# A change to a kernel

A Trainium2 kernel in raw Bass. Each change is traced through the code before it is run; then its result is given, and at the end why.

## The inputs

From the reference program:

~~~python
kernel_name = 'mk_prb_d1_jaxref_r4_a31bfd'
_drawn_inputs = setup_inputs
def setup_inputs(seed: int=0):
    np.random.seed(seed)
    _w = jnp.asarray
    def _L0_attn_setup():
        import jax, jax.numpy as jnp
        import numpy as np
        import math
        B, L, D_MODEL = (2, 512, 256)
        NUM_HEADS = 16
        FEATURE_DIM = 16
        HEAD_DIM = D_MODEL // NUM_HEADS
        EPS = 1e-12
        def taylor_exp(x):
            d = x.shape[-1]
            r2 = math.sqrt(2.0)
            rd = math.sqrt(d)
            rrd = math.sqrt(rd)
            x2 = (x[..., :, None] * x[..., None, :]).reshape(*x.shape[:-1], d * d) / r2
            ones = jnp.ones_like(x[..., :1])
            return jnp.concatenate([ones, x / rrd, x2 / rd], axis=-1)
        key = jax.random.key(seed)
        k0, k1, k2, k3, k4 = jax.random.split(key, 5)
        hidden_states = jax.random.normal(k0, (B, L, D_MODEL), dtype=jnp.float32)
        s = 1.0 / math.sqrt(D_MODEL)
        Wq = jax.random.normal(k1, (FEATURE_DIM * NUM_HEADS, D_MODEL), dtype=jnp.float32) * s
        Wk = jax.random.normal(k2, (FEATURE_DIM * NUM_HEADS, D_MODEL), dtype=jnp.float32) * s
        Wv = jax.random.normal(k3, (NUM_HEADS * HEAD_DIM, D_MODEL), dtype=jnp.float32) * s
        Wo = jax.random.normal(k4, (D_MODEL, NUM_HEADS * HEAD_DIM), dtype=jnp.float32) * s
        return {'hidden_states': hidden_states, 'Wq': Wq, 'Wk': Wk, 'Wv': Wv, 'Wo': Wo}
    _L0_attn_in = _L0_attn_setup()
    def _L0_ffn_setup():
        import jax, jax.numpy as jnp
        import numpy as np
        E = 8
        TOP_K = 2
        DIM = 256
        HID = 512
        key = jax.random.key(seed)
        k1, k2, k3, k4, k5 = jax.random.split(key, 5)
        s = 0.02
        x = jax.random.normal(k1, (2, 512, DIM), dtype=jnp.float32)
        Wg = jax.random.normal(k2, (DIM, E), dtype=jnp.float32) * s
        W1 = jax.random.normal(k3, (E, DIM, HID), dtype=jnp.float32) * s
        W2 = jax.random.normal(k4, (E, DIM, HID), dtype=jnp.float32) * s
        W3 = jax.random.normal(k5, (E, HID, DIM), dtype=jnp.float32) * s
        return {'x': x, 'Wg': Wg, 'W1': W1, 'W2': W2, 'W3': W3}
    _L0_ffn_in = _L0_ffn_setup()
    _d = {'L0_attn_hidden_states': _L0_attn_in['hidden_states'], 'L0_attn_Wq': _L0_attn_in['Wq'], 'L0_attn_Wk': _L0_attn_in['Wk'], 'L0_attn_Wv': _L0_attn_in['Wv'], 'L0_attn_Wo': _L0_attn_in['Wo'], 'L0_ffn_Wg': _L0_ffn_in['Wg'], 'L0_ffn_W1': _L0_ffn_in['W1'], 'L0_ffn_W2': _L0_ffn_in['W2'], 'L0_ffn_W3': _L0_ffn_in['W3']}
    _x0 = _d['L0_attn_hidden_states']
    _d['L0_attn_hidden_states'] = jax.random.normal(jax.random.fold_in(jax.random.key(seed), 1), (8, 512, 256), dtype=_x0.dtype)
    del _x0
    return _d
def setup_inputs(seed=0):
    import zlib
    import numpy as np
    out = dict(_drawn_inputs(seed))
    spreads = {}
    factors = {'L0_ffn_Wg': 3.884, 'L0_ffn_W1': 3.387, 'L0_ffn_W2': 3.356, 'L0_ffn_W3': 3.354}
    for name, (base, spread) in spreads.items():
        noise = np.random.default_rng([zlib.crc32(name.encode()), seed]).standard_normal(out[name].shape)
        drawn = base * np.exp(spread * noise) if base else spread * noise
        out[name] = jnp.asarray(drawn.astype(out[name].dtype))
    for name, factor in factors.items():
        out[name] = (out[name] * factor).astype(out[name].dtype)
    return out
~~~

## The kernel

This version passes the check below. Parts that the changes do not touch are left out, as marked.

~~~python
from contextlib import ExitStack
import concourse.bass as bass
from concourse import mybir
P = 128
NTOK = 4096
D = 256
NB = NTOK // P
NBATCH = 8
NE = 8
HID = 512
H = 16
NT = 2 * NB + NE - 1
NEG = -3.0e38
HA = 17
GR = 4
XW = D + NE + 8
VW = D + NE
PAIRS = 2 * NTOK // NBATCH
SPARE = 2 * NTOK
LAST = NBATCH - 1
NQ = 4 * NBATCH
UNITS = 11
W12_BY_POOL = (12, 14)
W12_WITH = {(1, 0): 0, (1, 2): 1, (2, 0): 2, (2, 2): 3, (3, 0): 4, (3, 2): 5, (4, 0): 6, (4, 2): 7, (6, 2): 8,
            (7, 2): 9, (7, 3): 10}
F32 = mybir.dt.float32
BF16 = mybir.dt.bfloat16
F32R = mybir.dt.float32r
I32 = mybir.dt.int32
U32 = mybir.dt.uint32
ALU = mybir.AluOpType
ACT = mybir.ActivationFunctionType
AX = mybir.AxisListType
PARTS = ((0, 0), (0, 1), (1, 0))
def slot_a(n):
    return [("v", 0, i) for i in range(4)] + [("C", 0, 0)] if n == 0 else []
def slot_b(n):
    b, qd = divmod(n, 4)
    steps = [("T", b, 0)] if qd == 0 else []
    if n:
        steps.append(("t", (n - 1) // 4, (n - 1) % 4))
    if qd == 0:
        steps.append(("c", b, 2))
    elif qd == 1:
        steps += [("x", b + 1, 0), ("x", b + 1, 1)] if b < LAST else []
    elif qd == 2:
        steps += [("c", b + 1, 0)] if b < LAST else []
    else:
        steps.append(("y", b, 0))
        steps += [("c", b + 1, 1)] if b < LAST else []
    return steps
def slot_c(n):
    b, qd = divmod(n, 4)
    if qd == 0:
        return ([("y", b - 1, 1)] if b else []) + [("c", b, 3)] + ([("r", 0, 0)] if b == 0 else [])
    if qd == 1:
        return ([("o", b - 1, 0)] if b else []) + ([("v", b + 1, 0), ("v", b + 1, 1)] if b < LAST else [])
    if qd == 2:
        return ([("v", b + 1, 2), ("v", b + 1, 3)] if b < LAST else [("G", 0, 0)]) + ([("o", b - 1, 1)] if b else [])
    return [("C", b + 1, 0), ("r", b + 1, 0)] if b < LAST else []
def sends_with(n):
    b, qd = divmod(n, 4)
    if b == 0:
        return (b, 4 * qd - 4, 4 * qd) if qd in (1, 2) else None
    return (b, 4 * qd, 4 * qd + 4) if qd < 2 else None
FIRST = (("x", 0, 0), ("x", 0, 1), ("c", 0, 0), ("c", 0, 1))
END = (("t", LAST, 3), ("y", LAST, 1), ("o", LAST, 0), ("o", LAST, 1))
def misc_uses():
    table, used = {}, [0, 0, 0]
    steps = list(FIRST)
    for n in range(NQ):
        steps += slot_a(n) + slot_b(n) + slot_c(n)
    for i, key in enumerate(steps + list(END)):
        used[i % 3] += 1
        table[key] = (i % 3, used[i % 3])
    return table, used
def pool_units(n):
    return sum(1 for u in W12_BY_POOL if u < n)
def build(nc, x, wqk, wv, wo, w12, w3, out):
    with ExitStack() as ctx:
        s = {}
        def signals(*names):
            for n in names:
                s[n] = ctx.enter_context(nc.semaphore(n))
        org = -(-nc.sbuf_base // 64) * 64
        room = (nc.sbuf_usable_end - org) // 32 * 8
        class Region:
            def __init__(self, lo, hi):
                self.at, self.hi = lo, hi
            def take(self, name, words, dt=F32, shape=None):
                lo, self.at = self.at, self.at + -(-words // 8) * 8
                assert self.at <= self.hi, (name, self.at, self.hi)
                n = words * 2 if dt == BF16 else words
                t = nc.alloc_sbuf_tensor_at(name, [P, n], dt, offset=org + 4 * lo)[:, :]
                if shape is None:
                    return t
                dims = "abcdef"[:len(shape)]
                return t.rearrange(f"p ({' '.join(dims)}) -> p {' '.join(dims)}", **dict(zip(dims, shape)))
        keep = Region(0, 344)
        ident = keep.take("ident", P)
        glist = keep.take("glist", 72, I32)
        texp = keep.take("texp", 72, I32)
        km = keep.take("km", 2)
        pidx = keep.take("pidx", 2, I32)
        pf = keep.take("pf", 2)
        warm = keep.take("warm", 1)
        A0 = room - 49152
        B0, D0, E0 = A0 + 8192, A0 + 16384, A0 + 32768
        W3h = Region(A0, B0).take("w3h", 8192, F32R, (NE * 4, D))
        W3l = Region(B0, D0).take("w3l", 8192, F32R, (NE * 4, D))
        W3r = Region(B0, D0).take("w3r", 8192, F32, (NE * 4, D))
        W12h = Region(D0, E0).take("w12h", 16384, F32R, (NE * 4, HID))
        W12l = Region(E0, room).take("w12l", 16384, F32R, (NE * 4, HID))
        W12r = Region(E0, room).take("w12r", 16384, F32, (NE * 4, HID))
        banks = ctx.enter_context(nc.psum_tensor("banks", [P, 8, 512], F32))
        rm = Region(344, A0)
        xg = rm.take("xg", GR * XW, F32, (GR, XW))
        xgh = rm.take("xgh", 256, F32R, (2, P))
        xgl = rm.take("xgl", 256, F32R, (2, P))
        hs = rm.take("hs", 512)
# ... lines 121 to 127 left out
        CT = rq.take("CT", 16, F32, (4, 4))
# ... lines 129 to 132 left out
        cum = rq.take("cum", 72, F32, (NE + 1, NE))
        gap = rq.take("gap", 64, F32, (NBATCH, NE))
        cb = rq.take("cb", NE)
        off = rq.take("off", NE)
        sel = rq.take("sel", 64, F32, (NBATCH, NE))
        cumt = rq.take("cumt", NE)
        gapt = rq.take("gapt", NE)
        rown = rq.take("rown", P)
        lists = rq.take("lists", P)
        def w3_hi(n, e):
            return Region(A0 + 1024 * n, A0 + 1024 * e)
        def w3_lo(n, e):
            return Region(B0 + 1024 * n, B0 + 1024 * e)
        def w12_hi(n):
            return Region(D0 + 1024 * n, D0 + 1024 * n + 1024)
        def w12_lo(n):
            return Region(E0 + 1024 * n, E0 + 1024 * n + 1024)
        Qs = [w3_hi(2 * g, 2 * g + 2).take(f"Qs{g}", 512) for g in range(2)]
        T0 = [w3_lo(2 * u, 2 * u + 2).take(f"T0{u}", 2048, F32, (4, 512)) for u in range(2)]
# ... lines 152 to 161 left out
        gt8 = rr.take("gt8", 64, F32, (NE, NE))
        step8 = rr.take("step8", 64, F32, (NBATCH, NE))
        iota = rr.take("iota", P)
        i128 = rr.take("i128", 32)
        ge8 = rr.take("ge8", 64, F32, (NE, NE))
        L = rr.take("L", 32, F32, (4, NE))
# ... lines 168 to 208 left out
        xs_d = nc.dram_tensor("xs_scr", (SPARE + P, XW), F32, kind="Internal").ap()
        xin = x.rearrange("(b i p) c -> b p i c", i=4, p=P)
        ores = out[0:NTOK, :].rearrange("(b i p) c -> b p i c", i=4, p=P)
        signals("c_ones", "c_id", "c_z", "c_cs0", "c_below", "c_one", "c_onesb", "c_trib", "c_iota", "c_ids", "c_p",
                "c_km", "c_b4", "d_z", "d_wqk", "d_wv", "d_wo", *(f"d_xc{i}" for i in range(4)),
                *(f"d_x{i}" for i in range(4)), "d_xs0", "d_xs1", *(f"d_o{i}" for i in range(4)),
                *(f"d_w{i}" for i in range(16)), *(f"d_t{i}" for i in range(NE)),
                "v_bn", "v_ag", "v_nt", "v_id", "c_pad", "v_xn", "p_x", "a_xh", "a_wa", "v_wa", "p_qk", "p_v",
                "p_s", "a_s", "g_mk", "p_av", "v_yw", "p_c", "p_ct", "p_t", "v_rd", "v_yn", "p_y", "a_yt", "p_o",
                "m0", "m1", "m2", "a_wh", "v_wl", "g_wl", "a_th", "v_tl",
                "v_rt", "v_M", "p_rk", "v_d", "a_ex", "v_slots", "v_te", "v_cw", "v_spare", "v_li", "p_gl", *(f"d_g{i}" for i in range(GR)), "p_gt", "a_gt", "v_gt", "p_h", "p_g",
                "a_si", "v_mu", "p_st", "a_st", "v_st", "p_yo", "v_yo", "d_sc")
        MISC, USED = misc_uses()
        def done(e, *key):
            m, n = MISC[key]
            e.wait_ge(s[f"m{m}"], n)
        def release(i, *key):
            i.then_inc(s[f"m{MISC[key][0]}"], 1)
        def bank(*key):
            return banks[:, 5 + MISC[key][0], :]
        def bb(ap, n=NB):
            return ap.unsqueeze(2).to_broadcast([P, n, NE])
        def be(ap, n=NB):
            return ap.unsqueeze(1).to_broadcast([P, n, NE])
        def unit(n):
            return slice(2 * n, 2 * n + 2)
        def rows(n):
            return slice(4 * n, 4 * n + 4)
        def x_landed(e, b):
            e.wait_ge(s[f"d_x{b % 4}"], 16 * (b // 4 + (b % 4 != 0)))
        def out_sent(e, b):
            e.wait_ge(s[f"d_o{b % 4}"], 32 * (b // 4 + 1))
        def sync_program(e):
# ... lines 242 to 245 left out
            e.wait_ge(s["v_spare"], 1)
            e.dma_start(xs_d[SPARE:SPARE + P, :], zero[:]).then_inc(s["d_z"], 16)
            e.dma_start(out[NTOK:NTOK + P, :], zero[:, 0:D]).then_inc(s["d_z"], 16)
            def store_out(b, h):
                done(e, "o", b, h)
                e.dma_start(ores[b][:, 2 * h:2 * h + 2, :], xa[b % 4][:, 2 * h:2 * h + 2, :]).then_inc(s[f"d_o{b % 4}"], 16)
            def load_w12(n):
                e.dma_start(W12r[:, unit(n), :], w12[:, unit(n), :]).then_inc(s[f"d_w{n}"], 16)
            def load_w3(n):
                e.dma_start(W3r[:, rows(n), :], w3[:, rows(n), :]).then_inc(s[f"d_t{n}"], 16)
            for b in range(NBATCH):
                if b == 0:
                    e.wait_ge(s["v_wa"], 3)
                if b < 4:
                    load_w12(2 * b)
                if b == LAST:
                    e.wait_ge(s["p_qk"], 4 * NBATCH)
                    load_w12(11)
                if b:
                    store_out(b - 1, 0)
                if b == LAST - 1:
                    e.wait_ge(s["p_v"], 4 * NBATCH)
                    load_w12(9)
                if b == LAST:
                    load_w12(12)
                if b:
# ... lines 272 to 274 left out
                if b:
                    out_sent(e, b - 1)
                    if b + 3 < NBATCH:
                        e.dma_start(xa[(b + 3) % 4][:], xin[b + 3]).then_inc(s[f"d_x{(b + 3) % 4}"], 16)
                if b == 5:
                    load_w12(8)
                elif b == 6:
                    load_w12(10)
            e.wait_ge(s["p_av"], NQ - 1)
            load_w3(0)
            load_w3(1)
            load_w12(13)
            e.wait_ge(s["p_av"], NQ)
            load_w3(2)
            store_out(LAST, 0)
            store_out(LAST, 1)
            load_w3(3)
            e.wait_ge(s["a_th"], 2)
            load_w3(4)
            e.wait_ge(s["p_t"], NQ)
            load_w3(5)
            e.wait_ge(s["a_th"], 3)
            done(e, "G", 0, 0)
            e.wait_ge(s["v_te"], 1)
            load_w3(6)
            e.wait_ge(s["p_o"], 2 * NBATCH)
            load_w12(14)
            e.wait_ge(s["a_th"], 4)
            load_w3(7)
            out_sent(e, LAST)
            load_w12(15)
        def gpsimd_program(e):
# ... lines 307 to 326 left out
            def mask(n):
                for v, sq in ((T0[n % 2][:, :, 0:P], 2), (T1[:, :, 0:P], 4), (T1[:, :, 384:512], 4), (T2[:, :, 0:P], 5)):
                    e.wait_ge(s["a_s"], 5 * n + sq)
                    e.affine_select(out=v, in_=v, pattern=[[0, 4], [1, P]], compare_op=ALU.is_ge, fill=-1.0, base=0,
                                    channel_multiplier=-1).then_inc(s["g_mk"], 1)
            def send(b, i0, i1):
                e.wait_ge(s["v_xn"], b + 1)
                e.wait_ge(s["v_id"], b + 1)
                e.wait_ge(s["v_slots"], b + 1)
                e.wait_ge(s["v_cw"], b + 1)
                for i in range(i0, i1):
                    k, blk = divmod(i, 4)
                    e.indirect_dma_start(xs_d, bass.IndirectOffsetOnAxis(slots[:, k, 4 * b + blk:4 * b + blk + 1].bitcast(U32), 0),
                                         xb[b % 2][:, blk, :], None).then_inc(s[f"d_xs{b % 2}"], 16)
            for n in range(NQ):
                mask(n)
                if sends_with(n):
                    send(*sends_with(n))
            def gather(t):
                if t >= GR:
                    e.wait_ge(s["d_sc"], 16 * (t - GR + 1))
                    e.wait_ge(s["p_gt"], t - GR + 1)
                e.indirect_dma_start(xg[:, t % GR, :], None, xs_d,
                                     bass.IndirectOffsetOnAxis(glist[:, t:t + 1].bitcast(U32), 0)).then_inc(s[f"d_g{t % GR}"], 16)
            def scatter(t):
                e.wait_ge(s["v_yo"], t + 1)
                if t == 0:
                    for b in range(4, NBATCH):
                        out_sent(e, b)
                    e.wait_ge(s["d_z"], 32)
                else:
                    e.wait_ge(s["d_sc"], 16 * t)
                e.indirect_dma_start(out, bass.IndirectOffsetOnAxis(xg[:, t % GR, D + NE:D + NE + 1].bitcast(U32), 0), yo[:, t % 2, :], None,
                                     compute_op=ALU.add).then_inc(s["d_sc"], 16)
            def w12_low(n):
                e.wait_ge(s["a_wh"], n + 1)
                e.tensor_tensor(W12l[:, unit(n), :], W12r[:, unit(n), :], W12h[:, unit(n), :].bitcast(F32),
                                ALU.subtract).then_inc(s["g_wl"], 1)
            done(e, "G", 0, 0)
            e.wait_ge(s["p_s"], 5 * NQ)
            e.wait_ge(s["d_xs0"], 512)
            e.wait_ge(s["d_xs1"], 512)
            e.wait_ge(s["d_z"], 32)
            for t in range(GR):
                gather(t)
            for t in range(NT):
                if t and t + GR <= NT:
                    gather(t + GR - 1)
                if UNITS + t in W12_BY_POOL:
                    w12_low(UNITS + t)
                scatter(t)
            e.wait_ge(s["d_sc"], 16 * NT)
        def scalar_program(e):
# ... lines 380 to 382 left out
            def squares0(n):
                for h in range(2):
                    e.wait_ge(s["p_s"], 5 * n + h + 1)
                    if n >= 2 and h == 0:
                        e.wait_ge(s["p_av"], n - 1)
                    e.activation(T0[n % 2][:, 2 * h:2 * h + 2, :], banks[:, 2 * h:2 * h + 2, :], ACT.Square, scale=0.25,
                                 bias=1.0).then_inc(s["a_s"], 1)
            def squares1(n):
                for h in range(2):
                    e.wait_ge(s["p_s"], 5 * n + h + 3)
                    if n and h == 0:
                        e.wait_ge(s["p_av"], n)
                    e.activation(T1[:, 2 * h:2 * h + 2, :], banks[:, 2 * h:2 * h + 2, :], ACT.Square, scale=0.25,
                                 bias=1.0).then_inc(s["a_s"], 1)
            def squares2(n):
                e.wait_ge(s["p_s"], 5 * n + 5)
                e.activation(T2[:], banks[:, 0:4, 0:256], ACT.Square, scale=0.25, bias=1.0).then_inc(s["a_s"], 1)
            def step(kind, b, k):
                if kind == "x":
                    e.wait_ge(s["p_x"], 2 * b + k + 1)
                    if b:
                        e.wait_ge(s["p_qk"], 4 * b)
                    e.activation(xTh[:, k, :], bank("x", b, k), ACT.Copy).then_inc(s["a_xh"], 1)
                elif kind == "c" and k % 2 == 0:
                    e.wait_ge(s["p_qk"], 4 * b + k + 1)
                    release(e.activation(Qs[k // 2][:], bank("c", b, k), ACT.Copy), "c", b, k)
                elif kind == "C":
                    e.wait_ge(s["p_c"], b + 1)
                    if b:
                        e.wait_ge(s["p_ct"], b)
                    else:
                        e.wait_ge(s["c_cs0"], 1)
                    release(e.activation(Cs[:, :, 0:HA], bank("C", b, 0)[:, 0:4 * HA].rearrange("p (r c) -> p r c", r=4),
                                         ACT.Copy), "C", b, 0)
                elif kind == "y":
                    e.wait_ge(s["p_y"], 2 * b + k + 1)
                    if b:
                        e.wait_ge(s["p_o"], 2 * b)
                    e.activation(yTh[:, k, :], bank("y", b, k), ACT.Copy).then_inc(s["a_yt"], 1)
            def exponent(b):
                e.wait_ge(s["v_d"], b + 1)
                e.activation(gx[:, 0, :], gx[:, 0, :], ACT.Exp).then_inc(s["a_ex"], 1)
            def w12_high(n):
                e.wait_ge(s[f"d_w{n}"], 16)
                e.activation(W12h[:, unit(n), :], W12r[:, unit(n), :], ACT.Copy).then_inc(s["a_wh"], 1)
            def w3_high(n):
                e.wait_ge(s[f"d_t{n}"], 16)
                e.activation(W3h[:, rows(n), :], W3r[:, rows(n), :], ACT.Copy).then_inc(s["a_th"], 1)
            e.wait_ge(s["d_wqk"], 16)
            e.activation(Wqh[:], wqk_r[:], ACT.Copy).then_inc(s["a_wa"], 1)
            e.wait_ge(s["d_wv"], 16)
            e.activation(Wvh[:], wv_r[:], ACT.Copy).then_inc(s["a_wa"], 1)
            for item in FIRST:
                step(*item)
            e.wait_ge(s["d_wo"], 16)
            e.activation(Woh[:], wo_r[:], ACT.Copy).then_inc(s["a_wa"], 1)
            for n in range(NQ):
                b, qd = divmod(n, 4)
                squares0(n)
                for item in slot_a(n):
                    step(*item)
                if (b, qd) in W12_WITH:
                    u = W12_WITH[b, qd]
                    if u == 8:
                        e.wait_ge(s["p_x"], 2 * NBATCH - 2)
                        e.wait_ge(s["d_xs0"], 512)
                    elif u == 9:
                        e.wait_ge(s["p_x"], 2 * NBATCH)
                        e.wait_ge(s["d_xs1"], 512)
                    elif u == 10:
                        e.wait_ge(s["p_v"], 4 * NBATCH)
                        e.wait_ge(s["d_z"], 32)
                    w12_high(u)
                squares1(n)
                for item in slot_b(n):
                    step(*item)
                squares2(n)
                if n == 0:
                    exponent(0)
                elif qd == 3 and b < LAST:
                    exponent(b + 1)
                for item in slot_c(n):
                    step(*item)
            def expert_x(t):
                e.wait_ge(s["p_gt"], t + 1)
                if t:
                    e.wait_ge(s["p_g"], t)
                e.activation(xgh[:], banks[:, 4, 0:256].rearrange("p (k n) -> p k n", k=2), ACT.Copy).then_inc(s["a_gt"], 1)
            def high_s(t):
                e.wait_ge(s["p_st"], t + 1)
                if t:
                    e.wait_ge(s["p_yo"], t)
                e.activation(sTh[:], banks[:, 5, :], ACT.Copy).then_inc(s["a_st"], 1)
            e.activation(warm[:, 0:1], pf[:, 0:1], ACT.Silu)
            expert_x(0)
            w3_high(0)
            step("y", LAST, 1)
            for t in range(NT + 1):
                if t >= 1:
                    high_s(t - 1)
                if t < NT:
                    e.wait_ge(s["p_h"], t + 1)
                    e.activation(hs[:], banks[:, 2 * (t % 2), :], ACT.Silu).then_inc(s["a_si"], 1)
                if t + 1 < NT:
                    expert_x(t + 1)
                if t + 1 < NE:
                    if t == 0:
                        e.wait_ge(s["p_av"], NQ)
                    w3_high(t + 1)
                if UNITS + t < 16:
                    if t == 2:
                        e.wait_ge(s["p_y"], 2 * NBATCH)
                    elif t == 3:
                        e.wait_ge(s["p_o"], 2 * NBATCH)
                    w12_high(UNITS + t)
        def vector_program(e):
            count = {"v_rt": 0, "v_M": 0, "v_d": 0, "v_slots": 0, "v_te": 0, "v_cw": 0, "v_spare": 0,
                     "v_li": 0, "v_nt": 0}
            def then(instruction, name="v_rt"):
                count[name] += 1
                instruction.then_inc(s[name], 1)
                e.wait_ge(s[name], count[name])
            def stats(b):
                u = b % 2
                if b:
                    x_landed(e, b)
                for t in range(4):
                    if b == 0:
                        e.wait_ge(s[f"d_xc{t}"], 16)
                    e.bn_stats(st6[:, u, t, :], xa[b % 4][:, t, :]).then_inc(s["v_bn"], 1)
                e.wait_ge(s["v_bn"], 4 * b + 4)
                for t in range(4):
                    e.bn_aggr(mv[:, u, t, :], st6[:, u, t, :]).then_inc(s["v_ag"], 1)
                e.wait_ge(s["v_ag"], 4 * b + 4)
            def rsqrt(b):
                u = b % 2
                v, r, a = sm[:, u, 0, :], sm[:, u, 1, :], sm[:, u, 2, :]
                then(e.tensor_scalar(v, mv[:, u, :, 1], 1e-5, None, ALU.add), "v_nt")
                then(e.tensor_scalar(a.bitcast(I32), v.bitcast(I32), 1, None, ALU.logical_shift_right), "v_nt")
                then(e.tensor_scalar(r.bitcast(I32), a.bitcast(I32), -1.0, float(0x5F3759DF), ALU.mult, ALU.add), "v_nt")
                for _ in range(3):
                    then(e.scalar_tensor_tensor(a, v, -0.5, r, ALU.mult, ALU.mult), "v_nt")
                    then(e.tensor_tensor(a, a, r, ALU.mult), "v_nt")
                    then(e.scalar_tensor_tensor(r, a, 1.5, r, ALU.add, ALU.mult), "v_nt")
            def norm_x(b):
                u = b % 2
                if b >= 2:
                    e.wait_ge(s["p_x"], 2 * (b - 2) + 2)
                    e.wait_ge(s[f"d_xs{u}"], 128 * (b // 2))
                for t in range(4):
                    i = e.tensor_scalar(xb[u][:, t, 0:D], xa[b % 4][:, t, :], mv[:, u, t, 0:1], sm[:, u, 1, t:t + 1],
                                        ALU.subtract, ALU.mult)
                i.then_inc(s["v_xn"], 1)
            def ids(b):
                e.tensor_copy(xb[b % 2][:, :, D + NE].bitcast(I32), ids_i[:, 4 * b:4 * b + 4]).then_inc(s["v_id"], 1)
            def w_low(n, lo, raw, hi):
                e.wait_ge(s["a_wa"], n)
                e.tensor_tensor(lo[:], raw[:], hi[:].bitcast(F32), ALU.subtract).then_inc(s["v_wa"], 1)
            def w12_low(n):
                e.wait_ge(s["a_wh"], n + 1)
                e.tensor_tensor(W12l[:, unit(n), :], W12r[:, unit(n), :], W12h[:, unit(n), :].bitcast(F32),
                                ALU.subtract).then_inc(s["v_wl"], 1)
            def w3_low(n):
                e.wait_ge(s["a_th"], n + 1)
                e.tensor_tensor(W3l[:, rows(n), :], W3r[:, rows(n), :], W3h[:, rows(n), :].bitcast(F32),
                                ALU.subtract).then_inc(s["v_tl"], 1)
            def copy_yw(n):
                e.wait_ge(s["p_av"], n + 1)
                if n >= 2:
                    e.wait_ge(s["p_t"], n - 1)
                done(e, "T", n // 4, 0)
                e.tensor_tensor(yw[:, n % 2, :].rearrange("p (i m) -> p i m", i=4), banks[:, 4, :].rearrange("p (i m) -> p i m", i=4),
                                CT[:, n % 4, :].unsqueeze(2).to_broadcast([P, 4, P]), ALU.add).then_inc(s["v_yw"], 1)
            def normalise(b, qd):
# ... lines 557 to 559 left out
                e.wait_ge(s["p_t"], n + 1)
                e.tensor_scalar(rd[:, u], y4[:, :, :, 16], 2e-12, None, ALU.add).then_inc(s["v_rd"], 1)
                e.wait_ge(s["v_rd"], 2 * n + 1)
                e.reciprocal(rd[:, u], rd[:, u]).then_inc(s["v_rd"], 1)
# ... lines 564 to 569 left out
            def step(kind, b, k):
                if kind == "x":
                    e.wait_ge(s["a_xh"], 2 * b + k + 1)
                    release(e.tensor_tensor(xTl[:, k, :], bank("x", b, k), xTh[:, k, :].bitcast(F32), ALU.subtract), "x", b, k)
                elif kind == "c" and k % 2:
                    e.wait_ge(s["p_qk"], 4 * b + k + 1)
                    if k == 1 and b:
                        e.wait_ge(s["p_s"], 5 * (4 * b - 2))
                    elif k == 3 and b:
                        e.wait_ge(s["p_s"], 5 * (4 * b))
                    e.wait_ge(s["c_km"], 1)
                    for h in range(2):
                        i = e.tensor_scalar(Ks[:, k // 2, h, :], bank("c", b, k), km[:, h:h + 1], None, ALU.mult)
                    release(i, "c", b, k)
                elif kind == "v":
                    e.wait_ge(s["p_v"], 4 * b + k + 1)
                    e.wait_ge(s["c_one"], 2)
                    if b >= 2:
                        e.wait_ge(s["p_av"], 4 * (b - 1))
                    e.tensor_copy(L[:, k, :], bank("v", b, k)[:, D:VW]).then_inc(s["v_rt"], 1)
                    count["v_rt"] += 1
                    i = e.tensor_copy(vau[b % 2][:, k, :, 0:16], bank("v", b, k)[:, 0:D].rearrange("p (h c) -> p h c", c=16))
                    release(i, "v", b, k)
                elif kind == "T":
                    e.wait_ge(s["p_ct"], b + 1)
                    if b:
                        e.wait_ge(s["v_yw"], 4 * b)
                    i = e.tensor_copy(CT[:], bank("T", b, 0)[:, 0:P].rearrange("p (q i) -> p q i", q=4)[:, :, 0:4])
                    release(i, "T", b, 0)
                elif kind == "t":
                    normalise(b, k)
                elif kind == "r":
                    places(b)
                elif kind == "G":
                    e.wait_ge(s["p_gl"], 1)
                    release(e.tensor_copy(glist[:], bank("G", 0, 0)[:, 0:72]), "G", 0, 0)
                elif kind == "y":
                    e.wait_ge(s["a_yt"], 2 * b + k + 1)
                    release(e.tensor_tensor(yTl[:, k, :], bank("y", b, k), yTh[:, k, :].bitcast(F32), ALU.subtract), "y", b, k)
                elif kind == "o":
                    e.wait_ge(s["p_o"], 2 * b + k + 1)
                    xr = xa[b % 4][:, 2 * k:2 * k + 2, :]
                    release(e.tensor_tensor(xr, bank("o", b, k).rearrange("p (i c) -> p i c", i=2), xr, ALU.add), "o", b, k)
            def top(b, k):
                e.wait_ge(s["v_rt"], count["v_rt"])
                then(e.tensor_reduce(m12[:, k], L[:], AX.X, ALU.max))
                then(e.tensor_tensor(eq[:], L[:], bb(m12[:, k], 4), ALU.is_equal))
                then(e.tensor_tensor(eq[:], eq[:], be(i8m[:], 4), ALU.mult))
                then(e.tensor_reduce(ix[:], eq[:], AX.X, ALU.min))
                then(e.tensor_tensor(oh[:, k], be(i8m[:], 4), bb(ix[:], 4), ALU.is_equal))
                if k == 0:
                    then(e.scalar_tensor_tensor(L[:], oh[:, 0], NEG, L[:], ALU.mult, ALU.add))
                    return
                if b:
                    e.wait_ge(s["p_rk"], b)
                then(e.tensor_tensor(Mb[:].rearrange("p (b e) -> p b e", e=NE), oh[:, 0], oh[:, 1], ALU.add), "v_M")
                then(e.tensor_tensor(gx[:, 0, :], m12[:, 1], m12[:, 0], ALU.subtract), "v_d")
            def gates(b):
                w = xb[b % 2][:, :, D:D + NE]
                e.wait_ge(s["a_ex"], b + 1)
                then(e.tensor_scalar(gx[:, 1, :], gx[:, 0, :], 1.0, None, ALU.add))
                then(e.reciprocal(gx[:, 1, :], gx[:, 1, :]))
                then(e.tensor_tensor(gx[:, 2, :], gx[:, 0, :], gx[:, 1, :], ALU.mult))
                then(e.tensor_tensor(w, oh[:, 0], bb(gx[:, 1, :], 4), ALU.mult))
                then(e.tensor_tensor(eq[:], oh[:, 1], bb(gx[:, 2, :], 4), ALU.mult))
                then(e.tensor_tensor(w, w, eq[:], ALU.add), "v_cw")
            def places(b):
# ... lines 637 to 645 left out
                for k in range(2):
                    then(e.tensor_tensor(eq[:], oh[:, k], rk[:], ALU.mult))
                    then(e.tensor_reduce(sf[:, k, :], eq[:], AX.X, ALU.add))
                then(e.tensor_scalar(slots[:, :, 4 * b:4 * b + 4], sf[:], float(PAIRS * b), None, ALU.add), "v_slots")
            def tiles():
                then(e.tensor_tensor(c32[:], cum[:, NBATCH, :].unsqueeze(2).to_broadcast([P, NE, 32]),
                                     i128[:].unsqueeze(1).to_broadcast([P, NE, 32]), ALU.is_gt))
                then(e.tensor_reduce(tl[:], c32[:], AX.X, ALU.add))
                then(e.tensor_scalar(tl[:], tl[:], 1.0, None, ALU.max))
                then(e.tensor_tensor(ge8[:], ge8[:], be(tl[:], NE), ALU.mult))
                then(e.tensor_reduce(end[:], ge8[:], AX.X, ALU.add))
                then(e.tensor_tensor(tl[:], end[:], tl[:], ALU.subtract))
            def rows_of_tiles():
                then(e.tensor_scalar(rk[:, 0, :], end[:], pf[:, 0:1], None, ALU.is_le))
                then(e.tensor_reduce(of[:, 0:1], rk[:, 0, :], AX.X, ALU.add))
                then(e.tensor_scalar(of[:, 0:1], of[:, 0:1], 7.0, None, ALU.min))
                then(e.tensor_scalar(rk[:, 1, :], i8, of[:, 0:1], None, ALU.is_equal))
                then(e.tensor_tensor(rk[:, 2, :], rk[:, 1, :], tl[:], ALU.mult))
                then(e.tensor_reduce(of[:, 1:2], rk[:, 2, :], AX.X, ALU.add))
                then(e.tensor_scalar(of[:, 1:2], of[:, 1:2], -128.0, pf[:, 1:2], ALU.mult, ALU.add))
                then(e.tensor_scalar(rown[:], iota[:], of[:, 1:2], None, ALU.add))
                then(e.tensor_tensor(sel[:], cum[:, 1:NE + 1, :], be(rk[:, 1, :], NE), ALU.mult))
                then(e.tensor_reduce(cumt[:], sel[:], AX.X, ALU.add))
                then(e.tensor_copy(step8[:, 0:1, :], gap[:, 0:1, :]))
                then(e.tensor_tensor(step8[:, 1:NE, :], gap[:, 1:NE, :], gap[:, 0:NE - 1, :], ALU.subtract))
            def rows_by_batch():
                then(e.tensor_tensor(sel[:], step8[:], be(rk[:, 1, :], NE), ALU.mult))
                then(e.tensor_reduce(gapt[:], sel[:], AX.X, ALU.add))
                then(e.tensor_scalar(lists[:], rown[:], gapt[:, 0:1], None, ALU.add))
                for b in range(1, NBATCH):
                    then(e.tensor_scalar(part[:], rown[:], cumt[:, b - 1:b], gapt[:, b:b + 1], ALU.is_ge, ALU.mult))
                    then(e.tensor_tensor(lists[:], lists[:], part[:], ALU.add))
                then(e.tensor_tensor(lists[:], lists[:], dummy[:], ALU.subtract))
                then(e.scalar_tensor_tensor(lists[:], rown[:], cumt[:, NE - 1:NE], lists[:], ALU.is_lt, ALU.mult))
                then(e.tensor_tensor(lists[:], lists[:], dummy[:], ALU.add), "v_li")
            def experts():
                then(e.tensor_tensor(cmp[:], iota[:, 0:72].unsqueeze(2).to_broadcast([P, 72, 7]),
                                     end[:, 0:7].unsqueeze(1).to_broadcast([P, 72, 7]), ALU.is_ge))
                then(e.tensor_reduce(tf[:], cmp[:], AX.X, ALU.add))
                then(e.tensor_copy(texp[:], tf[:]), "v_te")
            e.memset(banks[:, 4, :], 0.0).then_inc(s["c_b4"], 1)
            stats(0)
            rsqrt(0)
            norm_x(0)
            e.wait_ge(s["c_p"], 1)
            then(e.tensor_scalar(pidx[:, 1:2], pidx[:, 0:1], 4, 1, ALU.logical_shift_right, ALU.bitwise_and))
            then(e.tensor_copy(km[:, 1:2], pidx[:, 1:2]))
            then(e.tensor_copy(pf[:, 0:1], pidx[:, 0:1]))
            then(e.tensor_scalar(pf[:, 1:2], pf[:, 0:1], 128.0, None, ALU.mult))
            e.tensor_scalar(km[:, 0:1], km[:, 1:2], -1.0, 1.0, ALU.mult, ALU.add).then_inc(s["c_km"], 1)
            w_low(1, Wql, wqk_r, Wqh)
            w_low(2, Wvl, wv_r, Wvh)
            for item in FIRST:
                step(*item)
            stats(1)
            w_low(3, Wol, wo_r, Woh)
            rsqrt(1)
            norm_x(1)
            e.wait_ge(s["c_iota"], 1)
            then(e.tensor_copy(iota[:], iota_i[:]))
            then(e.tensor_scalar(dummy[:], iota[:], float(SPARE), None, ALU.add))
            then(e.memset(cum[:, 0, :], 0.0))
            then(e.tensor_tensor(gt8[:], bb(i8, NE), be(i8, NE), ALU.is_gt))
            e.wait_ge(s["c_z"], 1)
            then(e.tensor_scalar(zero[:, D + NE:D + NE + 1].bitcast(I32), pf[:, 0:1], float(NTOK), None, ALU.add), "v_spare")
            e.wait_ge(s["c_ids"], 1)
            e.wait_ge(s["c_pad"], 2)
            ids(0)
            ids(1)
            then(e.tensor_scalar(i8m[:], i8, -8.0, None, ALU.add))
            then(e.tensor_scalar(i128[:], iota[:, 0:32], 128.0, None, ALU.mult))
            then(e.tensor_tensor(ge8[:], bb(i8, NE), be(i8, NE), ALU.is_ge))
            for n in range(NQ):
                b, qd = divmod(n, 4)
                if n:
                    copy_yw(n - 1)
                if n == 1:
                    gates(0)
                elif b and qd == 0:
                    gates(b)
                for item in slot_a(n):
                    step(*item)
                if n == 0:
                    top(0, 0)
                    top(0, 1)
                elif qd == 3 and b < LAST:
                    top(b + 1, 1)
                for item in slot_b(n) + slot_c(n):
                    step(*item)
                if b < NBATCH - 2:
                    if qd == 1:
                        stats(b + 2)
                    elif qd == 3:
                        rsqrt(b + 2)
                        norm_x(b + 2)
                        ids(b + 2)
                if qd == 2 and b < LAST:
                    top(b + 1, 0)
                if (b, qd) in W12_WITH:
                    w12_low(W12_WITH[b, qd])
                if n == NQ - 5:
                    tiles()
                elif n == NQ - 4:
                    rows_of_tiles()
                    rows_by_batch()
                elif n == NQ - 3:
                    experts()
            copy_yw(NQ - 1)
            step("t", LAST, 3)
            def expert_x(t):
                e.wait_ge(s["a_gt"], t + 1)
                e.tensor_tensor(xgl[:], banks[:, 4, 0:256].rearrange("p (k n) -> p k n", k=2), xgh[:].bitcast(F32),
                                ALU.subtract).then_inc(s["v_gt"], 1)
            def low_s(t):
                e.wait_ge(s["a_st"], t + 1)
                e.tensor_tensor(sTl[:], banks[:, 5, :], sTh[:].bitcast(F32), ALU.subtract).then_inc(s["v_st"], 1)
            def weigh_y(t):
                expert = e.value_load(texp[0:1, t:t + 1], min_val=0, max_val=NE - 1)
                e.wait_ge(s["p_yo"], t + 1)
                if t >= 2:
                    e.wait_ge(s["d_sc"], 16 * (t - 1))
                e.tensor_scalar(yo[:, t % 2, :], banks[:, 6 + t % 2, 0:256], xg[:, t % GR, bass.ds(expert + D, 1)], None,
                                ALU.mult).then_inc(s["v_yo"], 1)
            expert_x(0)
            step("y", LAST, 1)
            step("o", LAST, 0)
            w3_low(0)
            for t in range(NT + 1):
                if t >= 1:
                    low_s(t - 1)
                if t < NT:
                    e.wait_ge(s["a_si"], t + 1)
                    e.wait_ge(s["p_g"], t + 1)
                    e.tensor_tensor(hs[:], banks[:, 2 * (t % 2) + 1, :], hs[:], ALU.mult).then_inc(s["v_mu"], 1)
                if t == 0:
                    step("o", LAST, 1)
                if t + 1 < NT:
                    expert_x(t + 1)
                if t + 1 < NE:
                    w3_low(t + 1)
                if UNITS + t < 16 and UNITS + t not in W12_BY_POOL:
                    w12_low(UNITS + t)
                if t >= 1:
                    weigh_y(t - 1)
        def tensor_program(e):
            def scores(n, part):
                b, qd = divmod(n, 4)
                g, h = divmod(qd, 2)
                if part == 0 and h == 0:
                    done(e, "c", b, 2 * g)
                    done(e, "c", b, 2 * g + 1)
                jobs = (((0, 0, 512, 0),), ((1, 0, 384, 128), (3, 384, 128, 384)), ((2, 0, 256, 256),))[part]
                for j, (jm, c0, w, q0) in enumerate(jobs):
                    for r in range(4):
                        if j == 0:
                            if part == 0 and n and r == 0:
                                e.wait_ge(s["a_s"], 5 * n)
                            elif part and r % 2 == 0:
                                e.wait_ge(s["a_s"], 5 * n + 2 * (part - 1) + r // 2 + 1)
                        rr = slice(32 * r, 32 * r + 32)
                        i = e.matmul(banks[:, r, c0:c0 + w], Ks[rr, g, h, jm * P:(jm + 1) * P], Qs[g][rr, q0:q0 + w],
                                     start=True, stop=True)
                        if j == len(jobs) - 1 and (r == 3 or (r == 1 and part < 2)):
                            i.then_inc(s["p_s"], 1)
            def attend(n):
# ... lines 811 to 814 left out
                if n:
                    e.wait_ge(s["v_yw"], n)
                else:
                    e.wait_ge(s["c_b4"], 1)
                for jm, w, v, mk in ((0, 512, T0[n % 2], 1), (1, 384, T1[:, :, 0:384], 2), (3, 128, T1[:, :, 384:512], 3),
# ... lines 820 to 825 left out
            def step(kind, b, k):
# ... lines 827 to 834 left out
                elif kind == "c":
# ... lines 836 to 838 left out
                    for j in range(2):
                        for q, (ai, wi) in enumerate(PARTS):
                            i = e.matmul(o, (Wqh, Wql)[wi][:, j, k * P:(k + 1) * P], (xTh, xTl)[ai][:, j, :],
                                         start=(j == 0 and q == 0), stop=(j == 1 and q == 2))
                    i.then_inc(s["p_qk"], 1)
                elif kind == "v":
# ... lines 845 to 847 left out
                    for j in range(2):
                        for q, (ai, wi) in enumerate(PARTS):
                            i = e.matmul(o[:, 0:VW], (xTh, xTl)[ai][:, j, k * P:(k + 1) * P], (Wvh, Wvl)[wi][:, j, :],
                                         start=(j == 0 and q == 0), stop=(j == 1 and q == 2))
                    i.then_inc(s["p_v"], 1)
                elif kind == "C":
                    for j in range(4):
# ... lines 855 to 877 left out
                elif kind == "o":
# ... lines 879 to 881 left out
                    for t in range(2):
                        for j in range(2):
                            for q, (ai, wi) in enumerate(PARTS):
                                i = e.matmul(o[:, t * D:(t + 1) * D], (yTh, yTl)[ai][:, j, (2 * k + t) * P:(2 * k + t + 1) * P],
                                             (Woh, Wol)[wi][:, j, :], start=(j == 0 and q == 0), stop=(j == 1 and q == 2))
                    i.then_inc(s["p_o"], 1)
                elif kind == "r":
# ... lines 889 to 898 left out
            def free(key):
                m, n = MISC[key]
                if n > 1:
                    e.wait_ge(s[f"m{m}"], n - 1)
            for item in FIRST:
                step(*item)
            for n in range(NQ):
                scores(n, 0)
                if n:
# ... lines 908 to 914 left out
                for item in slot_c(n):
                    step(*item)
            attend(NQ - 1)
            step("t", LAST, 3)
            def transpose_g(t):
                e.wait_ge(s[f"d_g{t % GR}"], 16 * (t // GR + 1))
                if t:
                    e.wait_ge(s["v_gt"], t)
                for k in range(2):
                    i = e.transpose(banks[:, 4, k * P:(k + 1) * P], xg[:, t % GR, k * P:(k + 1) * P], ident[:])
                i.then_inc(s["p_gt"], 1)
            expert = {}
            def up(t, m):
                e.wait_ge(s["v_gt"], t + 1)
                if t >= 2:
                    e.wait_ge(s["a_si" if m == 0 else "v_mu"], t - 1)
                for k in range(2):
                    for n, (a, w) in enumerate(((xgh, W12h), (xgh, W12l), (xgl, W12h))):
                        i = e.matmul(banks[:, 2 * (t % 2) + m, :], a[:, k, :], w[:, bass.ds(expert[t] * 4 + (2 * k + m), 1), :],
                                     start=(k == 0 and n == 0), stop=(k == 1 and n == 2))
                i.then_inc(s["p_h" if m == 0 else "p_g"], 1)
            def transpose_s(t):
                e.wait_ge(s["v_mu"], t + 1)
                if t:
                    e.wait_ge(s["v_st"], t)
                for k in range(4):
                    i = e.transpose(banks[:, 5, k * P:(k + 1) * P], hs[:, k * P:(k + 1) * P], ident[:])
                i.then_inc(s["p_st"], 1)
            def down(t):
                for n, (a, w) in enumerate(((sTh, W3h), (sTh, W3l), (sTl, W3h))):
                    if n == 0:
                        e.wait_ge(s["a_st"], t + 1)
                        if t >= 2:
                            e.wait_ge(s["v_yo"], t - 1)
                    if n == 2:
                        e.wait_ge(s["v_st"], t + 1)
                    for k in range(4):
                        i = e.matmul(banks[:, 6 + t % 2, 0:256], a[:, k * P:(k + 1) * P], w[:, bass.ds(expert[t] * 4 + k, 1), :],
                                     start=(k == 0 and n == 0), stop=(k == 3 and n == 2))
                i.then_inc(s["p_yo"], 1)
            def expert_of(t):
                expert[t] = e.value_load(texp[0:1, t:t + 1], min_val=0, max_val=NE - 1)
                if t < NE:
                    e.wait_ge(s["v_wl"], 2 * t + 2 - pool_units(2 * t + 2))
                    if pool_units(2 * t + 2):
                        e.wait_ge(s["g_wl"], pool_units(2 * t + 2))
            e.wait_ge(s["v_yw"], NQ)
            transpose_g(0)
            step("y", LAST, 1)
            e.wait_ge(s["v_te"], 1)
            e.wait_ge(s["a_s"], 5 * NQ)
            expert_of(0)
            up(0, 0)
            step("o", LAST, 0)
            up(0, 1)
            step("o", LAST, 1)
            transpose_g(1)
            for m in range(3):
# ... lines 973 to 991 left out
def kernel(L0_attn_hidden_states, L0_attn_Wq, L0_attn_Wk, L0_attn_Wv, L0_attn_Wo,
# ... lines 993 to 996 left out
    def rows(a):
        a = np.asarray(a)
        return a.reshape(2, P, a.shape[1]).transpose(1, 0, 2)
    def stacked(w):
        return w.reshape(D, 2, 2, 4, 16).transpose(0, 1, 3, 2, 4).reshape(D, 2, P)
    wq, wk, wv, wo = (np.asarray(w).T for w in (L0_attn_Wq, L0_attn_Wk, L0_attn_Wv, L0_attn_Wo))
    wqk = np.stack([stacked(wq), stacked(wk)], axis=2).reshape(D, 512)
# ... lines 1004 to 1014 left out
    args = [nc.dram_tensor(k, v.shape, mybir.dt.from_np(v.dtype), kind="ExternalInput").ap()
            for k, v in arrays.items()]
    args.append(nc.dram_tensor("out", (NTOK + P, D), F32, kind="ExternalOutput").ap())
    build(nc, *args)
    r = run_bass_kernel_spmd(nc, [arrays], core_ids=[0])
    return r.results[0]["out"][:NTOK].reshape(8, 512, D)
~~~

## The check

Each version is built for the chip and then run in the instruction-level simulator with its race detector on. The run must end, and the outputs must be finite and agree with the reference within bounds. A version can fail by a data race, a semaphore race, a deadlock, NaN or inf, wrong values, a read of memory that it has not written, or a refusal by the build. The simulator fills memory that was never written with NaN and refuses most reads of bytes that still belong to an earlier tile.

## Change 1, to the kernel above

~~~diff
--- before.py
+++ after.py
@@ -19,10 +19,10 @@
 SPARE = 2 * NTOK
 LAST = NBATCH - 1
 NQ = 4 * NBATCH
-UNITS = 11
+UNITS = 10
 W12_BY_POOL = (12, 14)
-W12_WITH = {(1, 0): 0, (1, 2): 1, (2, 0): 2, (2, 2): 3, (3, 0): 4, (3, 2): 5, (4, 0): 6, (4, 2): 7, (6, 2): 8,
-            (7, 2): 9, (7, 3): 10}
+W12_WITH = {(1, 0): 0, (1, 2): 1, (2, 0): 2, (2, 2): 3, (3, 0): 4, (3, 2): 5, (4, 0): 6, (4, 2): 7, (6, 3): 8,
+            (7, 3): 9}
 F32 = mybir.dt.float32
 BF16 = mybir.dt.bfloat16
 F32R = mybir.dt.float32r
@@ -52,17 +52,15 @@
 def slot_c(n):
     b, qd = divmod(n, 4)
     if qd == 0:
-        return ([("y", b - 1, 1)] if b else []) + [("c", b, 3)] + ([("r", 0, 0)] if b == 0 else [])
+        return ([("y", b - 1, 1)] if b else []) + [("c", b, 3), ("r", b, 0)]
     if qd == 1:
         return ([("o", b - 1, 0)] if b else []) + ([("v", b + 1, 0), ("v", b + 1, 1)] if b < LAST else [])
     if qd == 2:
-        return ([("v", b + 1, 2), ("v", b + 1, 3)] if b < LAST else [("G", 0, 0)]) + ([("o", b - 1, 1)] if b else [])
-    return [("C", b + 1, 0), ("r", b + 1, 0)] if b < LAST else []
+        return ([("v", b + 1, 2), ("v", b + 1, 3)] if b < LAST else []) + ([("o", b - 1, 1)] if b else [])
+    return [("C", b + 1, 0)] if b < LAST else [("G", 0, 0)]
 def sends_with(n):
     b, qd = divmod(n, 4)
-    if b == 0:
-        return (b, 4 * qd - 4, 4 * qd) if qd in (1, 2) else None
-    return (b, 4 * qd, 4 * qd + 4) if qd < 2 else None
+    return (b, 4 * qd - 4, 4 * qd) if qd in (1, 2) else None
 FIRST = (("x", 0, 0), ("x", 0, 1), ("c", 0, 0), ("c", 0, 1))
 END = (("t", LAST, 3), ("y", LAST, 1), ("o", LAST, 0), ("o", LAST, 1))
 def misc_uses():
@@ -449,18 +447,13 @@
                     elif u == 9:
                         e.wait_ge(s["p_x"], 2 * NBATCH)
                         e.wait_ge(s["d_xs1"], 512)
-                    elif u == 10:
-                        e.wait_ge(s["p_v"], 4 * NBATCH)
-                        e.wait_ge(s["d_z"], 32)
                     w12_high(u)
                 squares1(n)
                 for item in slot_b(n):
                     step(*item)
                 squares2(n)
-                if n == 0:
-                    exponent(0)
-                elif qd == 3 and b < LAST:
-                    exponent(b + 1)
+                if qd == 0:
+                    exponent(b)
                 for item in slot_c(n):
                     step(*item)
             def expert_x(t):
@@ -719,36 +712,32 @@
                 b, qd = divmod(n, 4)
                 if n:
                     copy_yw(n - 1)
-                if n == 1:
-                    gates(0)
-                elif b and qd == 0:
-                    gates(b)
                 for item in slot_a(n):
                     step(*item)
                 if n == 0:
                     top(0, 0)
                     top(0, 1)
-                elif qd == 3 and b < LAST:
-                    top(b + 1, 1)
                 for item in slot_b(n) + slot_c(n):
                     step(*item)
+                if qd == 0:
+                    gates(b)
                 if b < NBATCH - 2:
                     if qd == 1:
                         stats(b + 2)
+                        rsqrt(b + 2)
                     elif qd == 3:
-                        rsqrt(b + 2)
                         norm_x(b + 2)
                         ids(b + 2)
-                if qd == 2 and b < LAST:
-                    top(b + 1, 0)
+                if qd >= 2 and b < LAST:
+                    top(b + 1, qd - 2)
                 if (b, qd) in W12_WITH:
                     w12_low(W12_WITH[b, qd])
-                if n == NQ - 5:
+                if n == NQ - 4:
                     tiles()
-                elif n == NQ - 4:
+                elif n == NQ - 3:
                     rows_of_tiles()
                     rows_by_batch()
-                elif n == NQ - 3:
+                elif n == NQ - 2:
                     experts()
             copy_yw(NQ - 1)
             step("t", LAST, 3)
~~~

### Trace

1. Hunks in order.
 - `UNITS` 11→10, and `W12_WITH` moves unit 8 to (6,3), unit 9 to (7,3), and drops 10. This touches the W12h/W12l units, a_wh, v_wl and g_wl.
 - `slot_c`: ("r",b) moves from n=4b-1 to n=4b, and G from n=30 to n=31. This changes the misc bank rotation, m0..m2.
 - `sends_with`: every batch now sends at qd 1 and 2.
 - Scalar: the unit-10 waits on p_v and d_z go, and `exponent(b)` sits at n=4b.
 - Vector: `gates(b)` comes after slot_c at n=4b, `rsqrt` at qd 1, `top` at the ends of qd 2 and 3, and tiles/rows/experts one slot later.

2. Unit coverage. Attention covers 0..9. The scalar tail runs `w12_high(UNITS + t)` for t=0..5, giving 10..15. Vector takes 10, 11, 13, 15. Pool takes 12 at t=2 and 14 at t=4. Vector totals 10+4=14 and Pool totals 2. `expert_of(7)` asks for 16-2=14 and 2; `expert_of(5)` asks for 12; `expert_of(6)` asks for 13 and 1. Every unit is issued once and in order, so `a_wh >= n+1` names the right unit.

3. Can the later units deadlock the tail? Unit 15 is now made at t=5. Scalar there needs p_h 6, then `expert_x(6)` needs p_gt 7 and p_g 6. All of these come from up(5) and transpose_g(6), which precede expert 7. Pool at t=4 first gathers 7, needing d_sc 64, hence v_yo 4, from vector t=4. It then needs a_wh 15 from scalar t=4, which needs p_g 5 and p_gt 6; gather(5) is issued at Pool t=2. Unit 12 at Pool t=2 needs a_wh 13 from scalar t=2, with p_gt 4, p_g 3 and p_y 16. No ring forms on the printed lines. The tensor loop body at 973-991 is left out.

4. Removed waits of unit 10. Its write to W12h now follows `expert_x(0)`, which waited p_gt 1. The p_gt increment sits on a transpose issued after every `p_v` matmul, and the Trainium skill's TensorE page says matmuls start and complete in program order. That transpose waited d_g0 16, and Pool gathers only after `e.wait_ge(s["d_z"], 32)`. Both removed orders are restored by this chain.

5. Tail waits by t. `t == 2` waits p_y 16, formerly ahead of unit 13 and now ahead of 12, with 13 later still. `t == 3` waits p_o 16, formerly ahead of 14 and now ahead of 13. No high write precedes a wait that used to cover it.

6. Sends. n=4b+1 gives `(b,0,4)` and n=4b+2 gives `(b,4,8)`. b=0 is unchanged. d_xs0 gets 4 batches × 8 × 16 = 512, the last after mask(26). Unit 8 on scalar at n=27 waits 512; mask(26) needs a_s 135, already given by squares2(26). Unit 9 at n=31 waits on the send after mask(30), which needs a_s 155, also already given. Neither wait is circular.

7. xb reuse. `norm_x(b+2)` on vector at n=4b+3 waits `d_xs{u}` 128*((b+2)//2). For b=0 that is 128, the full batch, sent after masks 1 and 2. Vector has by then passed copy_yw(2), which needed p_av 3, hence those masks. At b=5, u=1, the count is 384 from batches 1, 3, 5, the last sent at n=22. `gates(b)` writes gate columns of xb[b%2] after norm_x(b) saw batch b-2 leave, and sends wait v_cw b+1.

8. Routing buffers. `top(b+1,0)` at n=4b+2 overwrites oh[:,0], L, m12 and eq. places(b) and gates(b) read oh at n=4b on the same queue, each followed by its own wait through `then`. `top(b+1,1)` waits p_rk b+1, meaning r(0..b), the last issued at n=4b, before it rewrites Mb. gx[:,0] is rewritten at 4b+3, after gates(b). v_d b+2 then precedes exponent(b+1) at n=4b+4. At n=0, top(0,1) precedes slot_b, so v_d 1 is given.

9. Does gates(b) inside slot n=4b block scalar? Vector waits a_ex b+1. Scalar needs squares2(4b), hence scores part 2. The vector steps these may depend on (T, t, and c releases) are in slot_b or slot_c, ahead of gates. exponent comes before scalar's slot_c and needs only v_d from slot 4b-1. Vector y(b-1,1) waits a_yt from scalar slot_c, after exponent, and gates follows that on vector. Acyclic.

10. v_rt: the unwaited increments of `v` at 4b+1 and 4b+2 are followed only by stats, and by rsqrt on v_nt; `top` first waits `count["v_rt"]`. No other v_rt wait falls between.

11. stats(b+2) then rsqrt(b+2) at qd 1: stats ends with v_ag 4(b+2)+4, and each rsqrt op waits through v_nt. sm[:,u] and mv[:,u] were last read by norm_x(b), two batches back. norm_x comes at qd 3.

12. Misc banks. MISC comes from the same slot functions that drive PE, vector and scalar. r is released by places at n=4b in all streams. G on PE at n=31 follows v_li from vector n=29. tiles at n=28 follows places(7) in slot_c(28), so cum row 8 is due by then. experts runs at n=30, and PE waits v_te before expert 0.

13. Could early weight loads hit routing scratch now used later? load_w12(12) follows o(6,0), vector n=29, while rows run at the end of n=29. load_w3(0), load_w3(1) and load_w12(13) follow p_av 31, which through v_yw reaches only vector work before n=30's experts. w3 rows 0..7 are T0[0] by its `w3_lo(0, 2)`, no scratch. The homes of rr and rq are in left-out lines. load_w3(6) waits both `done(e, "G", 0, 0)` and v_te, the ends of the lists and of experts, and those waits follow the moved code. No printed line places scratch in units 12 or 13.

14. G at n=31 on vector comes before w12_low(9), which waits a_wh 10; scalar gives that before squares1(31), after d_xs1 512 and p_x 16. Pool finishes its sends at n=30 and waits for G only after mask(31). Closed.

15. Weighing: units, counts, reuse waits and bank order all hold. The riskiest new access is the later scalar write of W12h unit 10 without its own waits, closed by `e.wait_ge(s["p_gt"], t + 1)` with Pool's `e.wait_ge(s["d_z"], 32)`. The residual doubt is the unseen placement of scratch against loads 12 and 13. The forecast is a pass.

Verdict before the run: it passes the check (chance of passing: 81 in 100).

### Result

The version passed the check. It also gave the right result on a Trainium2 chip.

## Why change 1 passed

A near version deadlocked:

~~~text
DeadlockException: Deadlock detected!
simulate(): machine quiescent with 21 timeline(s) still parked — deadlock:
  Core 0: ACT waits for PL, PL waits for ACT.
  Core 0: ACT is stuck at I-2230 (EventSemaphore, just before kernel.py:425): d_xs0 (Sem125) is 448 and must be >= 512. PL I-906 (DMACopy, kernel.py:337) would add 16, but comes 9 instructions after I-891, where PL is stuck; 3 more instructions would add to it.
  Core 0: PL is stuck at I-891 (RegisterMove, just before kernel.py:328): a_s (Sem168) is 132 and must be >= 134. ACT I-2234 (Activation, kernel.py:393) would add 1, but comes 3 instructions after I-2230, where ACT is stuck; 27 more instructions would add to it.
[cut]
~~~

From that version to this one:

~~~diff
--- before.py
+++ after.py
@@ -22,5 +22,5 @@
 UNITS = 10
 W12_BY_POOL = (12, 14)
-W12_WITH = {(1, 0): 0, (1, 2): 1, (2, 0): 2, (2, 2): 3, (3, 0): 4, (3, 2): 5, (4, 0): 6, (4, 2): 7, (6, 2): 8,
+W12_WITH = {(1, 0): 0, (1, 2): 1, (2, 0): 2, (2, 2): 3, (3, 0): 4, (3, 2): 5, (4, 0): 6, (4, 2): 7, (6, 3): 8,
             (7, 3): 9}
 F32 = mybir.dt.float32
~~~

The riskiest spot is unit 8. Scalar waits for all of d_xs0 before `w12_high(8)`, between `squares0(n)` and `squares1(n)`. The new `sends_with` moves batch 6's last four sends to n=26, after `mask(26)`. That mask waits for a_s up to 5·26+5 = 135.

In the near version unit 8 sat at (6, 2), so scalar stopped at n=26 with a_s = 5·26+2 = 132. The message names both sides. ACT needs d_xs0 >= 512 and sees 448 (three batches of 128, plus 64 from batch 6's first half). PL is stuck at a_s >= 134, the `T1` mask's first wait, which only `squares1(26)` behind ACT's own wait can satisfy.

The entry `(6, 3): 8` moves the wait to n=27. `squares2(26)` has then brought a_s to 135, so Pool can finish the mask and the sends, and 448+64 = 512 arrives. Unit 9 at (7, 3) is safe likewise: its last sends follow `mask(30)`, which needs 155.

In the kernel before the change, batch 6's sends ended at n=25, so (6, 2) was safe there.

The deciding rule comes from the code and the message: each engine runs its stream in order, so a wait must not stand ahead of the instruction that its signaller needs.

The trace in hindsight. The forecast was right. Step 6 decided it: mask(26) needs 135, "already given by squares2(26)", and 155 for unit 9; both recount correctly.

Step 9 is false at b=0 in "needs only v_d from slot 4b-1": there v_d comes from `top(0, 1)` in slot 0, as step 8 says. Step 10 is false in "followed only by stats, and by rsqrt on v_nt": `step("o", b-1, 1)`, `copy_yw` and normalise also follow, though no printed line among them waits on v_rt.

Step 3 (the tensor tail loop), step 12 (cum in places) and step 13 (scratch homes) rested partly on left-out lines. The pass in the simulator and the right result on the chip settle the doubt about loads 12 and 13 for the runs made.

To carry over. When a change delays sends that another engine waits for in the middle of a loop trip, compute the semaphore value that the sender's preceding waits need and check that the waiting engine has already issued those increments before it blocks.
